# A change to a kernel

A Trainium2 kernel in raw Bass. Each change is traced through the code before it is run; then its result is given, and at the end why.

## The inputs

From the reference program:

~~~python
kernel_name = 'mk_perceiver_d2_seqx_r8_5d47d2'
~~~

The reference program's inputs, by name, type and shape:

~~~text
x: float32 [2, 128, 256]
ctx_2048: float32 [2, 2048, 256]
itok_BxS_0_1023: int32 [2, 128]
L0_xattn_W_kvc: float32 [256, 64]
L0_xattn_W_dq: float32 [256, 96]
L0_xattn_W_uq: float32 [96, 2048]
L0_xattn_W_qr: float32 [96, 1024]
L0_xattn_W_uk: float32 [64, 2048]
L0_xattn_W_kr: float32 [64, 64]
L0_xattn_W_uv: float32 [64, 2048]
L0_xattn_W_o: float32 [2048, 256]
L0_attn_W_in: float32 [1024, 256]
L0_attn_conv_w: float32 [512, 4]
L0_attn_conv_b: float32 [512]
L0_attn_W_x: float32 [160, 512]
L0_attn_W_dt: float32 [512, 128]
L0_attn_b_dt: float32 [512]
L0_attn_A_log: float32 [512, 16]
L0_attn_Dp: float32 [512]
L0_attn_W_out: float32 [256, 512]
L0_ffn_W1: float32 [1024, 256]
L0_ffn_W2: float32 [256, 1024]
L1_xattn_Wq: float32 [256, 256]
L1_xattn_bq: float32 [256]
L1_xattn_Wkv: float32 [256, 512]
L1_xattn_bkv: float32 [512]
L1_xattn_Wp: float32 [256, 256]
L1_xattn_bp: float32 [256]
L1_attn_weight_qkv: float32 [768, 256]
L1_attn_weight_out: float32 [256, 256]
L1_ffn_router_weight: float32 [8, 256]
L1_ffn_sh_gate: float32 [1024, 256]
L1_ffn_sh_up: float32 [1024, 256]
L1_ffn_sh_down: float32 [256, 1024]
L1_ffn_r_gate: float32 [128, 256]
L1_ffn_r_up: float32 [128, 256]
L1_ffn_r_down: float32 [256, 128]
~~~

## The kernel

This version passes the check below. Parts that the changes do not touch are left out, as marked.

~~~python
from contextlib import ExitStack
import concourse.bass as bass
from concourse import mybir
ALU = mybir.AluOpType
ACT = mybir.ActivationFunctionType
AX = mybir.AxisListType
F32 = mybir.dt.float32
BF16 = mybir.dt.bfloat16
F16 = mybir.dt.float16
U8 = mybir.dt.uint8
I32 = mybir.dt.int32
P = 128
B, L, D = 2, 128, 256
T = B * L
CH = D // P
NKEY = 2048
KEYS = B * NKEY
EPS = 1e-5
NEG = -1e30
MAGIC = 12582912.0
H = 16
HD, KVC, QC, R = 128, 64, 96, 64
# ... lines 23 to 30 left out
DI, DS, DC, DR = 512, 16, 4, 128
ET = DI // P
# ... lines 33 to 35 left out
HW = D // H
PAIRS = H // 2
PR = 2 * 3 * HW
CK = 512
CT = CK // P
NC = KEYS // CK
KT = KEYS // P
QMAX = 127.0
LN255 = 5.541263545158426
E = 8
CST = 530
# ... lines 47 to 62 left out
        self.engine, self.semaphore, self.n, self.off = engine, semaphore, 0, 0
# ... lines 64 to 67 left out
def perceiver_kernel(nc, x_d, seg_d, segrep_d, ctx_d, rope_d, cst_d, w0a_d, w0q_d, w0b_d, w1_d, w2_d, w3_d, out_d):
    with ExitStack() as ctx:
        def sb(name, shape, dt=F32):
            return ctx.enter_context(nc.sbuf_tensor(name, shape, dt))
        def sem(name):
            return ctx.enter_context(nc.semaphore(name))
        def dram(name, shape, dt):
            return nc.dram_tensor(name, shape, dt).ap()
        ps = ctx.enter_context(nc.psum_tensor("ps", [P, 8, 512], F32))
        cst = sb("cst", [P, CST])
        ident, qcos, qsin = cst[:, 0:128], cst[:, 128:256], cst[:, 256:384]
        ones, negdiag, jidx = cst[:, 384:512], cst[:, 512:520], cst[:, 520:529]
        identb = sb("identb", [P, P], BF16)
        xres = sb("xres", [P, B, D])
# ... lines 82 to 89 left out
        vrow = sb("vrow", [P, PAIRS, KT * 2 * HW], F16)
        arena = sb("arena", [P, ARENA])
        at = [0]
        def phase(start=0):
            at[0] = start
        def take(shape, dt=F32, rows=P):
            n = 1
            for s in shape:
                n *= s
            words = n if dt in (F32, I32) else (n + 1) // 2 if dt in (BF16, F16) else n // 4
            a = arena[0:rows, at[0]:at[0] + words]
            at[0] += words
            assert at[0] <= ARENA, (at[0], ARENA)
            if dt != F32:
                a = a.bitcast(dt)
            if len(shape) > 1:
                names = "abcd"[:len(shape)]
                a = a.rearrange(f"p ({' '.join(names)}) -> p {' '.join(names)}",
                                **{k: s for k, s in zip(names[1:], shape[1:])})
            return a
# ... lines 110 to 170 left out
        w_x = part(ET * (DR + 2 * DS)).rearrange("p (c n) -> p c n", c=ET)
        w_dt = part(DI)
# ... lines 173 to 177 left out
        b_k, b_v = part(D), part(CH)
# ... lines 179 to 181 left out
        zT = take([ET * T])
        acc = take([ET, T])
        th = take([ET * T])
        xc = take([ET * T])
        dtT = take([T])
        bcT = take([T], rows=2 * DS)
# ... lines 188 to 192 left out
        hst = take([2, ET * T])
        hc = take([2, ET, T])
        bc = take([2, 2, T])
        w2_at = at[0]
        w2 = take([W2])
        cx = take([CT, D])
        cT = take([CH, CK])
        kmx = take([CT * H])
        ksc = take([CT * H])
        krs = take([CT * H])
        vq_at = at[0]
        kb = take([CT, D])
# ... lines 205 to 214 stand in the diff
        vqb = take([CH, KEYS], BF16)
        w_f1 = w2[:, 0:CH * FF].rearrange("p (c n) -> p c n", c=CH)
        w_f2 = w2[:, CH * FF:CH * FF + FT * D].rearrange("p (c n) -> p c n", c=FT)
        phase()
        hq = take([FT, T])
        aT = take([FT, T])
        assert at[0] <= w2_at
        phase()
# ... lines 223 to 228 stand in the diff
        oall = take([PAIRS, 4, HW])
        zall = take([PAIRS, 4])
# ... lines 231 to 235 left out
        zs = take([2, 2, 4])
        tail_at = at[0]
# ... lines 238 to 243 stand in the diff
        qrs = take([B * H])
        q3 = take([B * H, 3, HW], BF16)
        phase(tail_at)
# ... lines 247 to 261 left out
        tz = take([B])
        comb = take([B])
# ... lines 264 to 270 stand in the diff
        w_p = take([CH, D])
        b_p = take([D])
        w3a = at[0] - w3_at
# ... lines 274 to 278 left out
        w_rt = take([CH, E])
# ... lines 280 to 287 stand in the diff
        ld_segg = sem("ld_segg")
        ld_w0a = sem("ld_w0a")
# ... lines 290 to 294 left out
        kc_sb = sem("kc_sb")
        st_kv = sem("st_kv")
# ... lines 297 to 321 stand in the diff
        st_out = sem("st_out")
        half = sem("half")
        ln_var = sem("ln_var")
        ln_rstd = sem("ln_rstd")
        idx_ready = sem("idx_ready")
# ... lines 327 to 338 stand in the diff
        p8_set = sem("p8_set")
        mx_ready = sem("mx_ready")
# ... lines 341 to 359 left out
        pt_tr = sem("pt_tr")
        pt_sb = sem("pt_sb")
# ... lines 362 to 386 stand in the diff
        ptr_sb = [sem(f"ptr_sb{k}") for k in range(2)]
        on_cols = sem("on_cols")
# ... lines 389 to 403 left out
        sc_ps = sem("sc_ps")
        probs = sem("probs")
# ... lines 406 to 420 stand in the diff
        qkv_used = sem("qkv_used")
        moe_out = sem("moe_out")
        act_chain = sem("act_chain")
        kt_scr = dram("kt_scr", (PR, PAIRS, KEYS), BF16)
        kv_scr = dram("kv_scr", (T, WIN, KVC), F32)
        bc_scr = dram("bc_scr", (DS, 2, T), F32)
        def bank(k, at_, n, row=0, rows=P):
            return ps[row:row + rows, k, at_:at_ + n]
        block = ctx.enter_context(nc.Block())
        @block.sync
        def _(sp):
            sp.dma_start(seg_i[:, :], seg_d).then_inc(ld_seg, 16)
            sp.dma_start(xres[:, :, :], x_d).then_inc(ld_x, 16)
            sp.dma_start(cst[:, :], cst_d).then_inc(ld_cst, 16)
# ... lines 435 to 442 left out
            sp.wait_ge(pe_step, WABS)
# ... lines 444 to 456 left out
            chunk(6)
            chunk(7)
# ... lines 459 to 473 stand in the diff
                                 .rearrange("p o t -> p (o t)")).then_inc(ld_b[s], 16)
                for s in range(2):
# ... lines 476 to 484 stand in the diff
            def pair(it, kk, n):
                sp.dma_start(kqs[:, kk, 0:KEYS], kt_scr[:, bass.ds(n, 1), :].rearrange("r o k -> r (o k)")).then_inc(ld_kqs[kk], 16)
                sp.dma_start(kqs[:, kk, KEYS:KEYS + 2 * T], qz[:, bass.ds(n, 1), :, :].rearrange("r o h t -> r (o h t)"))\
                  .then_inc(ld_kqs[kk], 16)
            def pair_values(it, kk, n):
                sp.dma_start(sqs[:, kk, :], sqa[:, bass.ds(n, 1), :].rearrange("q o n -> q (o n)")).then_inc(ld_sqs[kk], 16)
# ... lines 491 to 496 stand in the diff
                for kk in range(2):
                    sp.wait_ge(s_ps, 4 * (8 * it + 4 * kk + 4))
                    pair(it, kk, nxt[kk])
                    sp.wait_ge(ptr_used, 4 * (8 * it + 4 * kk + 4) + 4)
                    pair_values(it, kk, nxt[kk])
            sp.wait_ge(y_ready, 2)
            sp.dma_start(out_d, xres[:, :, :]).then_inc(st_out, 16)
            sp.wait_ge(st_out, 16)
        @block.gpsimd
        def _(pool):
            pool.memset(neghalf[:, :], -0.5).then_inc(half, 1)
            pool.wait_ge(half, 1)
# ... lines 509 to 528 left out
            for c in range(NC):
                b, k = c * B // NC, c % (NC // B)
# ... lines 531 to 533 left out
                if k > 1:
# ... lines 535 to 541 stand in the diff
                pool.tensor_tensor(dbx[:, s], u[:, :, :], bc[:, s, 0, :].unsqueeze(1).broadcast_to([P, ET, T]), ALU.mult)\
                    .then_inc(dbx_ready, 1)
            pool.nop().then_inc(dbx_ready, 2)
            pool.nop().then_inc(kq_ready, 1)
            wide = [P, CT * H, HW]
            def scaled(i):
                pool.wait_ge(krs_ready, i + 1)
                pool.tensor_tensor(tq[:, :, :], kb.rearrange("p t (h d) -> p (t h) d", h=H),
                                   krs.unsqueeze(2).broadcast_to(wide), ALU.mult).then_inc(tq_ready, 1)
# ... lines 551 to 559 stand in the diff
                input_of(i + 1, 1)
                scaled(i + 1)
            quantised(NC - 1)
            root(2)
            root(3)
            pool.wait_ge(pe_step, FF_OUT)
# ... lines 566 to 572 left out
            pool.nop().then_inc(hmask_ready, 1)
# ... lines 574 to 576 left out
            def exponent(it, j):
                u, kk = 8 * it + j, j // 4
                if j % 4 == 0:
                    pool.wait_ge(ld_sqs[kk], 16 * it + 16)
# ... lines 581 to 591 left out
        def _(act):
            link = Chain(act, act_chain)
            def columns(k):
                act.wait_ge(ln_tr, k + 1)
                act.activation(xnT.rearrange("p c t -> p (c t)"), bank(7, 0, 512), ACT.Copy).then_inc(ln_cols, 1)
# ... lines 597 to 600 left out
            half = R // 2
# ... lines 602 to 638 left out
            for n in range(6):
                act.wait_ge(kt_tr, n + 1)
                act.activation(kcat[:, n // 3, 3 * (n % 3):3 * (n % 3) + 3, :],
                               bank(4 + n % 2, 0, 3 * P).rearrange("p (j k) -> p j k", j=3), ACT.Copy).then_inc(kt_sb, 1)
            act.wait_ge(pe_step, WVO)
# ... lines 644 to 650 left out
            act.wait_ge(pe_step, MTR)
            act.activation(mT[:, :], bank(7, 8, B * CH), ACT.Copy, scale=1.0 / NKEY).then_inc(mtr_sb, 1)
            act.wait_ge(pe_step, MLAT)
            act.activation(kvm.rearrange("p (b g) k -> p b g k", b=B),
                           bank(7, 64, B * KVC, 0, 1).rearrange("p (b k) -> p b k", b=B).unsqueeze(2)
                           .broadcast_to([1, B, GB, KVC]), ACT.Copy).then_inc(kvm_ready, 1)
            for n in range(8):
                act.wait_ge(pt_tr, n + 1)
                act.activation(pT[0:GK1, 4 * n:4 * n + 4, :], bank(2 + n % 2, 0, 512, 0, GK1)
                               .rearrange("p (g r) -> p g r", g=4), ACT.Copy).then_inc(pt_sb, 1)
            columns(1)
            for m in range(4):
                act.wait_ge(xz, m + 1)
                if m < 2:
                    act.activation(xpad[:, 2 * m:2 * m + 2, :, DC - 1:LP], bank(m, 0, 512)
                                   .rearrange("p (t b l) -> p t b l", t=2, b=B), ACT.Copy).then_inc(xz_sb, 1)
                else:
                    act.activation(zT[:, (m - 2) * 512:(m - 1) * 512], bank(m, 0, 512), ACT.Copy).then_inc(xz_sb, 1)
# ... lines 669 to 676 stand in the diff
            act.wait_ge(dlin_ps, 1)
            link(act.activation(th[:, :], acc.rearrange("p t n -> p (t n)"), ACT.Abs))
            link(act.activation(th[:, :], th[:, :], ACT.Exp, scale=-1.0))
            act.activation(th[:, :], th[:, :], ACT.Ln, bias=1.0).then_inc(sp_ln, 1)
            act.wait_ge(aneg_ready, 1)
            act.wait_ge(delta_ready, 1)
            def decay(i, s):
                act.wait_ge(h_ready, 2 * i + s + 1)
                for t in range(ET):
                    ins = act.activation(dA[:, s, t, :].rearrange("p (b l) -> p b l", b=B)[:, :, 1:L],
# ... lines 687 to 700 stand in the diff
                    act.activation(vT[:, m, bass.ds(CK * i, CK)], bank(m, 0, CK), ACT.Identity, bias=b_v[:, m:m + 1])\
                       .then_inc(v_sb, 1)
            def first_part(i):
                act.wait_ge(kq_ready, i + 2)
                act.wait_ge(ktc_tr, 4 * i + 1)
                act.activation(k3.rearrange("k t h a d -> k (t h) a d")[:, :, 0, :], kq[:, :, :], ACT.Copy).then_inc(k_hi, 1)
            def second_part(i):
                act.wait_ge(r1_ready, i + 1)
                act.activation(k3.rearrange("k t h a d -> k (t h) a d")[:, :, 1, :], r1[:, :, :], ACT.Copy).then_inc(k_hi, 1)
            def key_columns(i):
                for n in (0, 2):
                    act.wait_ge(ktc_tr, 4 * i + n + 2)
                    if n == 0:
                        act.wait_ge(kt_stored, 16 * i + 16)
                    act.activation(ktc[:, 2 * n:2 * n + 2, :].rearrange("p a k -> p (a k)"),
                                   bank(4 + n % 2, 0, 512, 0, PR).bitcast(BF16), ACT.Copy).then_inc(ktc_sb[0], 1)
            def keys_out(i):
                act.wait_ge(ktc_sb[0], 2 * i + 3)
                act.wait_ge(ktc_sb[1], 2 * i + 3)
# ... lines 720 to 726 stand in the diff
                context_columns(i + 1)
                first_part(i)
                decay(i + 1, 1)
                second_part(i)
# ... lines 731 to 756 stand in the diff
                    act.wait_ge(nb_ready, u + 1)
                    act.wait_ge(t_ps, 4 * u + 4)
                    if j % 4 == 0:
                        act.wait_ge(ld_sqs[kk], 16 * it + 16)
                        act.wait_ge(o_read, 2 * it + j // 4 + 1)
                keys = slice(half * KEYS // 2, (half + 1) * KEYS // 2)
                out8 = p8[:, j % 2, half * KEYS:(half + 1) * KEYS].rearrange("q (n w a e) -> q n a w e", w=P, a=2, e=2)
                act.activation(out8[:, :, :, :, 0], s_sb[:, j % 2, keys].rearrange("q (n a w) -> q n a w", a=2, w=P), ACT.Exp,
                               bias=nb[:, j % 2:j % 2 + 1], scale=sqs[:, kk, j % 4:j % 4 + 1],
                               accum_out=zs[:, kk, half, j % 4:j % 4 + 1]).then_inc(p_ready, 1)
# ... lines 767 to 777 left out
            act.nop().then_inc(ptr_sb[1], 2)
            act.nop().then_inc(p_ready, 4)
# ... lines 780 to 788 left out
            act.wait_ge(pe_step, ON_TR)
            for c in range(CH):
                act.activation(onT[:, c, :], bank(4, c * T, T), ACT.Copy, scale=vsc[:, c:c + 1]).then_inc(on_cols, 1)
            columns(4)
            act.wait_ge(pe_step, QKV)
            act.activation(q1[:, :], bank(2, 0, D), ACT.Copy, scale=HW ** -0.5).then_inc(q1_sb, 1)
# ... lines 795 to 808 left out
        def _(dve):
# ... lines 810 to 892 left out
            for b in range(B):
# ... lines 894 to 897 left out
                dve.tensor_tensor(s, s, m.unsqueeze(2).broadcast_to([P, GB, GK1]), ALU.mult).then_inc(probs, 1)
# ... lines 899 to 902 left out
            dve.wait_ge(pe_step, MLA_OUT)
# ... lines 904 to 910 left out
            for k in range(DC):
                for t in range(ET):
                    if k == 0 and t % 2 == 0:
                        dve.wait_ge(xz_sb, t // 2 + 1)
# ... lines 915 to 923 left out
            acc_f = acc.rearrange("p t n -> p (t n)")
            dve.wait_ge(xc_tanh, 1)
            link(dve.scalar_tensor_tensor(out=xc[:, :], in0=th[:, :], scalar=1.0, in1=acc_f, op0=ALU.add, op1=ALU.mult))
# ... lines 927 to 932 stand in the diff
            ins.then_inc(dlin_ps, 1)
            dve.wait_ge(sp_ln, 1)
            delta_f, u_f = delta.rearrange("p t n -> p (t n)"), u.rearrange("p t n -> p (t n)")
            dve.scalar_tensor_tensor(out=delta_f, in0=acc_f, scalar=0.0, in1=th[:, :], op0=ALU.max, op1=ALU.add)\
               .then_inc(delta_ready, 1)
            dve.wait_ge(delta_ready, 1)
            dve.tensor_tensor(u_f, delta_f, xc[:, :], ALU.mult).then_inc(u_ready, 1)
# ... lines 940 to 949 stand in the diff
                dve.tensor_tensor_scan(hst[:, s, :], dA[:, s].rearrange("p t n -> p (t n)"),
                                       dbx[:, s].rearrange("p t n -> p (t n)"), 0.0, ALU.mult, ALU.add).then_inc(h_ready, 1)
                dve.wait_ge(h_ready, 2 * i + s + 3)
                dve.wait_ge(hc_used, 2 * i + s + 1)
                dve.wait_ge(ld_c[s], 16 * i + 16)
# ... lines 955 to 971 stand in the diff
                dve.tensor_scalar(tq_f, tq_f, MAGIC - QMAX, MAGIC, ALU.max, ALU.subtract).then_inc(k_int, 1)
            def second_part(i):
                dve.wait_ge(k_hi, 2 * i + 1)
                dve.tensor_tensor(r1[:, :, :], kq[:, :, :], k3v[:, :, 0, :], ALU.subtract).then_inc(r1_ready, 1)
            def third_part(i):
# ... lines 977 to 982 stand in the diff
                    if n == 1:
                        dve.wait_ge(kt_stored, 16 * i + 16)
# ... lines 985 to 991 stand in the diff
                integers(i)
# ... lines 993 to 998 stand in the diff
            assert link.n == start + KV_LINKS
# ... lines 1000 to 1036 stand in the diff
            link(dve.tensor_tensor(qb.rearrange("p (b h) d -> p b (h d)", b=B), bank(0, 0, 512).rearrange("p (b d) -> p b d", b=B),
                                   b_q.unsqueeze(1).broadcast_to([P, B, D]), ALU.add))
            link(dve.tensor_reduce(qmx[:, :], qb, AX.X, ALU.max, apply_absolute_value=True))
            link(dve.tensor_scalar(qsc[:, :], qmx[:, :], HW ** -0.5 / QMAX, 1e-8, ALU.mult, ALU.max))
            link(dve.reciprocal(qrs[:, :], qsc[:, :]))
            link(dve.scalar_tensor_tensor(out=qb, in0=qb, scalar=HW ** -0.5, in1=qrs.unsqueeze(2).broadcast_to([P, B * H, HW]),
# ... lines 1043 to 1050 left out
            dve.wait_ge(pe_step, Q_TR)
# ... lines 1052 to 1058 left out
            dve.nop().then_inc(ptr_sb[0], 2)
            dve.nop().then_inc(s_read, 2)
            dve.nop().then_inc(o_read, 2)
            def maxima(it, j, c):
# ... lines 1063 to 1069 left out
                if c == 3:
                    dve.wait_ge(s_read, 4 * u + 6)
                    dve.tensor_reduce(mx1[:, j % 2:j % 2 + 1], mxs[:, j % 2, :], AX.X, ALU.max).then_inc(mx_ready, 1)
# ... lines 1073 to 1156 left out
        def _(pe):
            def columns(k):
                pe.wait_ge(ln_rows, 2 * (k + 1))
                for c in range(CH):
                    for b in range(B):
                        mm = pe.transpose(bank(7, c * T + b * L, P), xn[:, b, c * P:(c + 1) * P], ident)
                mm.then_inc(ln_tr, 1)
# ... lines 1164 to 1285 left out
            columns(1)
            pe.wait_ge(ld_w1, 16)
            pe.wait_ge(ln_cols, 2)
            for m in range(2 * ET):
                for c in range(CH):
                    mm = pe.matmul(bank(m // 2, (m % 2) * T, T), w_in[:, c, m * P:(m + 1) * P], xnT[:, c, :],
# ... lines 1292 to 1320 stand in the diff
            pe.nop().then_inc(hc_used, 2)
            def turned(i):
                pe.wait_ge(ld_cx, 16 * i + 16)
                pe.wait_ge(v_sb, 2 * i + 2)
                for t in range(CT):
                    for c in range(CH):
                        mm = pe.transpose(bank(c, t * P, P), cx[:, t, c * P:(c + 1) * P], ident)
                mm.then_inc(cx_tr, 1)
            def keys(i):
                pe.wait_ge(cT_sb, 2 * i + 2)
                pe.wait_ge(kb_sb, 2 * i + 2)
                for t in range(CT):
                    for c in range(CH):
                        mm = pe.matmul(bank(2 + t // 2, (t % 2) * D, D), cT[:, c, t * P:(t + 1) * P], w_kv[:, c, 0:D],
                                       start=(c == 0), stop=(c == CH - 1))
                    if t % 2:
                        mm.then_inc(k_ps, 1)
            def values_of(i, m):
                for c in range(CH):
# ... lines 1340 to 1345 stand in the diff
                    pe.wait_ge(ktc_sb[n % 2], 2 * i + n // 2 + 1)
                    for o in range(2):
                        p = 2 * n + o
                        for t in range(CT):
# ... lines 1350 to 1359 stand in the diff
                keys(i + 1)
                key_columns(i, 0)
                values_of(i + 1, 0)
                key_columns(i, 1)
                values_of(i + 1, 1)
# ... lines 1365 to 1384 stand in the diff
                for t in range(ET):
# ... lines 1386 to 1395 stand in the diff
                    mm = pe.matmul(bank(m // 2, (m % 2) * T, T), w_f1[:, c, m * P:(m + 1) * P], xnT[:, c, :],
                                   start=(c == 0), stop=(c == CH - 1))
# ... lines 1398 to 1403 stand in the diff
                                   start=(m == 0), stop=(m == FT - 1))
            mm.then_inc(pe_step, 1)
            columns(3)
            pe.wait_ge(ln_cols, 4)
            pe.wait_ge(ld_w3a, 16)
            for b in range(B):
                for c in range(CH):
# ... lines 1411 to 1416 stand in the diff
                    dst = bank(1 + b, 0, 512, 0, PR).bitcast(BF16)[:, p * P:(p + 1) * P]
                    mm = pe.transpose(dst, q3[:, b * H + 2 * p:b * H + 2 * p + 2].rearrange("q h a d -> q (h a d)"), identb[:, :])
            mm.then_inc(pe_step, 1)
            pe.wait_ge(qz_ready, 2)
            pe.nop().then_inc(ptr_used, 4)
            pe.nop().then_inc(t_ps, 8)
            def scores(it, j, c):
                u, kk = 8 * it + j, j // 4
                if j % 4 == 0 and c == 0:
                    pe.wait_ge(ld_kqs[kk], 32 * it + 32)
# ... lines 1427 to 1444 left out
            def weighted(it, j, c):
                u, kk = 8 * it + j, j // 4
                pe.wait_ge(ptr_sb[c % 2], 2 * u + c // 2 + 3)
                if j % 4 == 0 and c == 0:
                    pe.wait_ge(ld_vss[kk], 16 * it + 16)
# ... lines 1450 to 1464 left out
                    elif j:
                        weighted(*unit(it, j - 1), c + 2)
# ... lines 1467 to 1472 stand in the diff
                    turn(it, j)
            for j in range(1, 8):
# ... lines 1475 to 1535 left out
def constants():
    import numpy as np
    half = R // 2
# ... lines 1539 to 1542 left out
    cst = np.zeros((P, CST), np.float32)
# ... lines 1544 to 1551 left out
def kernel(**inputs):
# ... lines 1553 to 1587 left out
    w2 = np.concatenate([rows(a["L0_ffn_W1"].T), rows(a["L0_ffn_W2"].T)], 1)
    def beside(s, r):
        return np.concatenate([rows(s).reshape(P, CH, -1), rows(r).reshape(P, CH, -1)], 2).reshape(P, -1)
    w3 = np.concatenate([
# ... lines 1592 to 1597 left out
    cst, rope = constants()
# ... lines 1599 to 1612 left out
~~~

## The check

Each version is built for the chip and then run in the instruction-level simulator with its race detector on. The run must end, and the outputs must be finite and agree with the reference within bounds. A version can fail by a data race, a semaphore race, a deadlock, NaN or inf, wrong values, a read of memory that it has not written, or a refusal by the build. The simulator fills memory that was never written with NaN and refuses most reads of bytes that still belong to an earlier tile. The race detector takes semaphore waits and drains, with what follows from them, as order. Queue order serves between TensorE's matmuls and transposes, except in the row-tile case below; on another engine it does not order a compute instruction's write after an earlier compute instruction's read, whatever the distance. It also counts as data races, when nothing orders them, two engines on one PSUM bank and 32-partition quadrant, reads included; two matmuls from different row tiles of one tiling mode into one bank and quadrant; and two Pool instructions in which different Q7 cores both read or both write the same 16 partitions, the cores being counted from each operand's start partition. A wait on an engine's compute instruction covers its earlier compute instructions. Most reads of SBUF or PSUM bytes last written under another tensor's name are refused, padding included.

## Change 1, to the kernel above

~~~diff
--- before.py
+++ after.py
@@ -205,10 +205,11 @@
         tq = take([CT * H, HW])
         kq = take([CT * H, HW])
         r1 = take([CT * H, HW])
+        k3_at = at[0]
         k3 = take([CT, H, 3, HW], BF16)
         ktc = take([PAIRS, CK], BF16, rows=PR)
         vT = take([CH, KEYS])
-        vmx = take([CH])
+        vmx = take([CH, NC + 1])
         vsc = sb("vsc", [P, CH])
         vrs = take([CH])
         phase(vq_at)
@@ -223,6 +224,7 @@
         kqs = take([2, KEYS + 2 * T], BF16, rows=PR)
         vss = take([2, KT * 2 * HW], F16)
         sqs = take([2, 8])
+        s_at = at[0]
         s_sb = take([2, KEYS])
         p8 = take([2, KEYS * 2], U8)
         ptr = take([4, 1024], F16)
@@ -238,6 +240,7 @@
         qz = take([PAIRS, 2, T], BF16, rows=PR)
         sqa = take([PAIRS, 8])
         hmask = take([2], rows=PR)
+        phase(s_at)
         qb = take([B * H, HW])
         qmx = take([B * H])
         qsc = take([B * H])
@@ -264,7 +267,8 @@
         tg = take([2, T])
         ga = take([2, T])
         hT = take([FT + 1, T])
-        w3_at = max(at[0], tail_at + 3100)
+        assert at[0] <= k3_at
+        w3_at = k3_at
         phase(w3_at)
         w_q = take([CH, D])
         b_q = take([D])
@@ -280,8 +284,8 @@
         assert at[0] == w3_at + W3, (at[0] - w3_at, W3)
         w3 = arena[:, w3_at:w3_at + W3]
         pe_step = sem("pe_step")
-        (WABS, QLAT, WVO, MTR, MLAT, MLA_OUT, DBC, DLIN, Y_DONE, MIX_OUT, FF_OUT, Q_PS, Q_TR, ON_TR, X_OUT,
-         QKV, OA_TR, SA_OUT, LOGITS) = range(1, 20)
+        (WABS, QLAT, WVO, MTR, MLAT, MLA_OUT, DBC, DLIN, MIX_OUT, FF_OUT, Q_PS, Q_TR, ON_TR, X_OUT, QKV,
+         OA_TR, SA_OUT, LOGITS) = range(1, 19)
         ld_seg = sem("ld_seg")
         ld_x = sem("ld_x")
         ld_cst = sem("ld_cst")
@@ -297,25 +301,27 @@
         ld_kvg = sem("ld_kvg")
         ld_w1 = sem("ld_w1")
         kvm_ready = sem("kvm_ready")
-        dt_sb = sem("dt_sb")
-        st_bc = sem("st_bc")
         mla_done = sem("mla_done")
-        ld_w2 = sem("ld_w2")
         cx_tr = sem("cx_tr")
         ld_cx = sem("ld_cx")
         dbx_ready = sem("dbx_ready")
         ld_b = [sem(f"ld_b{k}") for k in range(2)]
         hc_made = sem("hc_made")
         ld_c = [sem(f"ld_c{k}") for k in range(2)]
-        vr_sb = sem("vr_sb")
+        ld_w2 = sem("ld_w2")
+        dt_sb = sem("dt_sb")
+        st_bc = sem("st_bc")
+        ktc_tr = sem("ktc_tr")
+        ld_w3a = sem("ld_w3a")
+        vq_ready = sem("vq_ready")
         kt_stored = sem("kt_stored")
-        ld_w3a = sem("ld_w3a")
         ld_w3b = sem("ld_w3b")
         qz_ready = sem("qz_ready")
         sqa_ready = sem("sqa_ready")
         ld_kqs = [sem(f"ld_kqs{k}") for k in range(2)]
         ld_sqs = [sem(f"ld_sqs{k}") for k in range(2)]
         ld_vss = [sem(f"ld_vss{k}") for k in range(2)]
+        vr_sb = sem("vr_sb")
         s_ps = sem("s_ps")
         ptr_used = sem("ptr_used")
         y_ready = sem("y_ready")
@@ -327,12 +333,12 @@
         got_rows = [sem(f"got_rows{k}") for k in range(2)]
         rq_ready = sem("rq_ready")
         qr_sb = sem("qr_sb")
-        u_ready = sem("u_ready")
         h_ready = sem("h_ready")
         kq_ready = sem("kq_ready")
         krs_ready = sem("krs_ready")
         tq_ready = sem("tq_ready")
         k_int = sem("k_int")
+        u_ready = sem("u_ready")
         hmask_set = sem("hmask_set")
         hmask_ready = sem("hmask_ready")
         ln255_set = sem("ln255_set")
@@ -362,25 +368,24 @@
         xz = sem("xz")
         xz_sb = sem("xz_sb")
         aneg_ready = sem("aneg_ready")
+        v_sb = sem("v_sb")
+        ktc_sb = [sem(f"ktc_sb{k}") for k in range(2)]
+        v_ps = sem("v_ps")
+        cT_sb = sem("cT_sb")
         conv = sem("conv")
         xc_tanh = sem("xc_tanh")
+        z_tanh = sem("z_tanh")
         dlin_ps = sem("dlin_ps")
         sp_ln = sem("sp_ln")
         delta_ready = sem("delta_ready")
         dA_ready = sem("dA_ready")
-        v_sb = sem("v_sb")
-        ktc_sb = [sem(f"ktc_sb{k}") for k in range(2)]
-        v_ps = sem("v_ps")
-        cT_sb = sem("cT_sb")
-        ktc_tr = sem("ktc_tr")
         k_hi = sem("k_hi")
         r1_ready = sem("r1_ready")
+        v_round = sem("v_round")
         vsc_ready = sem("vsc_ready")
-        v_round = sem("v_round")
-        z_tanh = sem("z_tanh")
-        vr_tr = sem("vr_tr")
         ff_q = sem("ff_q")
         ff_a = sem("ff_a")
+        vr_tr = sem("vr_tr")
         t_ps = sem("t_ps")
         o_read = sem("o_read")
         p_ready = sem("p_ready")
@@ -406,15 +411,17 @@
         pv0 = sem("pv0")
         ot_sb = sem("ot_sb")
         xc_ready = sem("xc_ready")
+        kb_sb = sem("kb_sb")
+        k_ps = sem("k_ps")
         skip = sem("skip")
-        kb_sb = sem("kb_sb")
         hc_used = sem("hc_used")
-        k_ps = sem("k_ps")
         k3_ready = sem("k3_ready")
+        vmx_made = sem("vmx_made")
         gated = sem("gated")
-        vq_ready = sem("vq_ready")
         mix_add = sem("mix_add")
         ff_h = sem("ff_h")
+        vq_clip = sem("vq_clip")
+        ff_add = sem("ff_add")
         q3_ready = sem("q3_ready")
         s_read = sem("s_read")
         on_rows = sem("on_rows")
@@ -459,15 +466,11 @@
             sp.dma_start(w1[:, :], w1_d).then_inc(ld_w1, 16)
             sp.wait_ge(kvm_ready, 1)
             sp.dma_start(kvg[GK:GK1, :, :], kvm[:, :, :]).then_inc(ld_kvg, 16)
-            sp.wait_ge(dt_sb, 2)
-            sp.dma_start(bc_scr.rearrange("s a t -> a s t"), bcT[0:2 * DS, :]).then_inc(st_bc, 16)
-            sp.wait_ge(st_bc, 16)
             sp.wait_ge(mla_done, 1)
-            sp.dma_start(w2[:, :], w2_d).then_inc(ld_w2, 16)
-            with sp.Fori(0, NC) as i:
-                key0, states = sp.snap(i * CK), [sp.snap(2 * i + s) for s in range(2)]
+            def context(i, key0):
                 sp.wait_ge(cx_tr, i + 1)
                 sp.dma_start(cx[:, :, :], ctx_d[bass.ds(key0, CK), :].rearrange("(p t) d -> p t d", t=CT)).then_inc(ld_cx, 16)
+            def inputs(i, states):
                 for s in range(2):
                     sp.wait_ge(dbx_ready, 2 * i + s + 1)
                     sp.dma_start(bc[:, s, 0], bc_scr[bass.ds(states[s], 1), 0, :].partition_broadcast(P)
@@ -476,9 +479,20 @@
                     sp.wait_ge(hc_made, 2 * i + s + 1)
                     sp.dma_start(bc[:, s, 1], bc_scr[bass.ds(states[s], 1), 1, :].partition_broadcast(P)
                                  .rearrange("p o t -> p (o t)")).then_inc(ld_c[s], 16)
-            sp.wait_ge(vr_sb, 8)
+            context(0, 0)
+            sp.dma_start(w2[:, :], w2_d).then_inc(ld_w2, 16)
+            sp.wait_ge(dt_sb, 2)
+            sp.dma_start(bc_scr.rearrange("s a t -> a s t"), bcT[0:2 * DS, :]).then_inc(st_bc, 16)
+            sp.wait_ge(st_bc, 16)
+            with sp.Fori(0, NC - 1) as i:
+                key0, states = sp.snap(i * CK + CK), [sp.snap(2 * i + s) for s in range(2)]
+                inputs(i, states)
+                context(i + 1, key0)
+            inputs(NC - 1, [2 * (NC - 1) + s for s in range(2)])
+            sp.wait_ge(ktc_tr, 4 * NC + 1)
+            sp.dma_start(w3[:, 0:w3a], w3_d[:, 0:w3a]).then_inc(ld_w3a, 16)
+            sp.wait_ge(vq_ready, 4)
             sp.wait_ge(kt_stored, 16 * NC + 16)
-            sp.dma_start(w3[:, 0:w3a], w3_d[:, 0:w3a]).then_inc(ld_w3a, 16)
             sp.dma_start(w3[:, w3a:W3], w3_d[:, w3a:W3]).then_inc(ld_w3b, 16)
             sp.wait_ge(qz_ready, 2)
             sp.wait_ge(sqa_ready, 1)
@@ -491,6 +505,8 @@
                 sp.dma_start(vss[:, kk, :], vrow[:, bass.ds(n, 1), :].rearrange("k o n -> k (o n)")).then_inc(ld_vss[kk], 16)
             for kk in range(2):
                 pair(0, kk, kk)
+            sp.wait_ge(vr_sb, 8)
+            for kk in range(2):
                 pair_values(0, kk, kk)
             with sp.Fori(0, 3) as it:
                 nxt = [sp.snap(2 * it + 2 + kk) for kk in range(2)]
@@ -535,7 +551,6 @@
                     pool.wait_ge(csum, adds(c) - 1)
                 pool.tensor_tensor(csums[:, b], cs[:, 0] if k == 1 else csums[:, b], cs[:, c % 2], ALU.add).then_inc(csum, 1)
             root(1)
-            pool.wait_ge(u_ready, 1)
             def input_of(i, s):
                 pool.wait_ge(ld_b[s], 16 * i + 16)
                 pool.wait_ge(h_ready, 2 * i + s + 1)
@@ -551,9 +566,10 @@
             def quantised(i):
                 pool.wait_ge(k_int, i + 1)
                 pool.tensor_tensor(kq[:, :, :], tq[:, :, :], ksc.unsqueeze(2).broadcast_to(wide), ALU.mult).then_inc(kq_ready, 1)
+            scaled(0)
+            pool.wait_ge(u_ready, 1)
             input_of(0, 0)
             input_of(0, 1)
-            scaled(0)
             with pool.Fori(0, NC - 1) as i:
                 input_of(i + 1, 0)
                 quantised(i)
@@ -669,8 +685,18 @@
             act.wait_ge(ld_w1, 16)
             link(act.activation(aneg[:, :, :], a_log, ACT.Exp))
             act.activation(aneg[:, :, :], aneg[:, :, :], ACT.Copy, scale=-1.0).then_inc(aneg_ready, 1)
+            act.nop().then_inc(v_sb, 2)
+            act.nop().then_inc(ktc_sb[0], 1)
+            act.nop().then_inc(kt_stored, 16)
+            def context_columns(i):
+                act.wait_ge(cx_tr, i + 2)
+                act.wait_ge(v_ps, 2 * i + 2)
+                for c in range(CH):
+                    act.activation(cT[:, c, :], bank(c, 0, CK), ACT.Copy).then_inc(cT_sb, 1)
+            context_columns(0)
             act.wait_ge(conv, 1)
             act.activation(th[:, :], acc.rearrange("p t n -> p (t n)"), ACT.Tanh, scale=0.5).then_inc(xc_tanh, 1)
+            act.activation(hst[:, 0, :], zT[:, :], ACT.Tanh, scale=0.5).then_inc(z_tanh, 1)
             act.wait_ge(pe_step, DBC)
             act.activation(dtT[:, :], bank(4, 0, T), ACT.Copy).then_inc(dt_sb, 1)
             act.activation(bcT[0:2 * DS, :], bank(4, T, T, 0, 2 * DS), ACT.Copy).then_inc(dt_sb, 1)
@@ -687,14 +713,6 @@
                                          delta[:, t, :].rearrange("p (b l) -> p b l", b=B)[:, :, 1:L], ACT.Exp,
                                          scale=aneg[:, t, bass.ds(2 * i + s, 1)])
                 ins.then_inc(dA_ready, 1)
-            act.nop().then_inc(v_sb, 2)
-            act.nop().then_inc(ktc_sb[0], 1)
-            act.nop().then_inc(kt_stored, 16)
-            def context_columns(i):
-                act.wait_ge(cx_tr, i + 2)
-                act.wait_ge(v_ps, 2 * i + 2)
-                for c in range(CH):
-                    act.activation(cT[:, c, :], bank(c, 0, CK), ACT.Copy).then_inc(cT_sb, 1)
             def values_of(i):
                 for m in range(CH):
                     act.wait_ge(v_ps, 2 * i + m + 3)
@@ -720,7 +738,6 @@
                 act.dma_start(kt_scr[:, :, bass.ds(i * CK, CK)], ktc[:, :, :]).then_inc(kt_stored, 16)
             decay(0, 0)
             decay(0, 1)
-            context_columns(0)
             values_of(0)
             with act.Fori(0, NC - 1) as i:
                 decay(i + 1, 0)
@@ -731,26 +748,30 @@
                 key_columns(i)
                 values_of(i + 1)
                 keys_out(i)
+            def rounded(n):
+                v = vT[:, n // 2, (n % 2) * KEYS // 2:(n % 2 + 1) * KEYS // 2]
+                act.activation(v, v, ACT.Identity, bias=cst[:, 529:530], scale=vrs[:, n // 2:n // 2 + 1]).then_inc(v_round, 1)
             first_part(NC - 1)
             second_part(NC - 1)
+            act.wait_ge(vsc_ready, 1)
+            rounded(0)
             key_columns(NC - 1)
+            rounded(1)
+            columns(2)
             keys_out(NC - 1)
-            act.wait_ge(vsc_ready, 1)
-            for m in range(CH):
-                act.activation(vT[:, m, :], vT[:, m, :], ACT.Identity, bias=cst[:, 529:530], scale=vrs[:, m:m + 1]).then_inc(v_round, 1)
-            act.activation(th[:, :], zT[:, :], ACT.Tanh, scale=0.5).then_inc(z_tanh, 1)
-            for n in range(8):
-                m, q = n // 4, n % 4
-                act.wait_ge(vr_tr, n + 1)
-                act.activation(vrow.rearrange("k p (t n) -> k t p n", n=2 * HW)[:, 8 * q:8 * q + 8, 4 * m:4 * m + 4, :],
-                               bank(n % 2, 0, 512).bitcast(BF16).rearrange("k (t p n) -> k t p n", t=8, p=4), ACT.Copy)\
-                   .then_inc(vr_sb, 1)
-            columns(2)
+            rounded(2)
+            rounded(3)
             for n in range(4):
                 act.wait_ge(ff_q, n + 1)
                 act.activation(aT[:, 2 * n:2 * n + 2, :], hq[:, 2 * n:2 * n + 2, :], ACT.Gelu_apprx_tanh, scale=0.1)\
                    .then_inc(ff_a, 1)
             columns(3)
+            for n in range(8):
+                m, q = n // 4, n % 4
+                act.wait_ge(vr_tr, n + 1)
+                act.activation(vrow.rearrange("k p (t n) -> k t p n", n=2 * HW)[:, 8 * q:8 * q + 8, 4 * m:4 * m + 4, :],
+                               bank(5 + n % 2, 0, 512).bitcast(BF16).rearrange("k (t p n) -> k t p n", t=8, p=4), ACT.Copy)\
+                   .then_inc(vr_sb, 1)
             def probabilities(it, j, half):
                 u, kk = 8 * it + j, j // 4
                 if half == 0:
@@ -927,6 +948,24 @@
             dve.tensor_scalar(xc[:, :], xc[:, :], 0.5, None, ALU.mult).then_inc(xc_ready, 1)
             dve.wait_ge(xc_ready, 1)
             tq_f = tq.rearrange("p a b -> p (a b)")
+            dve.nop().then_inc(h_ready, 2)
+            dve.nop().then_inc(hc_made, 2)
+            dve.nop().then_inc(kb_sb, 2)
+            dve.nop().then_inc(ktc_sb[1], 1)
+            def scale_of(i):
+                dve.wait_ge(kq_ready, i + 1)
+                for n in range(2):
+                    dve.wait_ge(k_ps, 2 * i + n + 1)
+                    dve.tensor_tensor(kb[:, 2 * n:2 * n + 2, :], bank(2 + n, 0, 512).rearrange("p (t d) -> p t d", t=2),
+                                      b_k.unsqueeze(1).broadcast_to([P, 2, D]), ALU.add).then_inc(kb_sb, 1)
+                dve.wait_ge(kb_sb, 2 * i + 4)
+                link(dve.tensor_reduce(kmx[:, :], kb.rearrange("p t (h d) -> p (t h) d", h=H), AX.X, ALU.max,
+                                       apply_absolute_value=True))
+                link(dve.tensor_scalar(ksc[:, :], kmx[:, :], 1.0 / QMAX, 1e-8, ALU.mult, ALU.max))
+                dve.reciprocal(krs[:, :], ksc[:, :]).then_inc(krs_ready, 1)
+            scale_of(0)
+            dve.wait_ge(z_tanh, 1)
+            link(dve.scalar_tensor_tensor(out=zT[:, :], in0=hst[:, 0, :], scalar=1.0, in1=zT[:, :], op0=ALU.add, op1=ALU.mult))
             dve.wait_ge(pe_step, DLIN)
             for t in range(ET):
                 ins = dve.tensor_scalar(acc[:, t, :], bank(5 + t // 2, (t % 2) * T, T), b_dt[:, t:t + 1], None, ALU.add)
@@ -940,10 +979,6 @@
             for t in range(ET):
                 ins = dve.tensor_scalar(acc_f[:, t * T:(t + 1) * T], xc[:, t * T:(t + 1) * T], dskip[:, t:t + 1], None, ALU.mult)
             ins.then_inc(skip, 1)
-            dve.nop().then_inc(h_ready, 2)
-            dve.nop().then_inc(hc_made, 2)
-            dve.nop().then_inc(kb_sb, 2)
-            dve.nop().then_inc(ktc_sb[1], 1)
             def state(i, s):
                 dve.wait_ge(dA_ready, 2 * i + s + 1)
                 dve.wait_ge(dbx_ready, 2 * i + s + 3)
@@ -955,17 +990,6 @@
                 dve.tensor_tensor(hc[:, s], hst[:, s, :].rearrange("p (t n) -> p t n", t=ET),
                                   bc[:, s, 1, :].unsqueeze(1).broadcast_to([P, ET, T]), ALU.mult).then_inc(hc_made, 1)
             k3v = k3.rearrange("k t h a d -> k (t h) a d")
-            def scale_of(i):
-                dve.wait_ge(kq_ready, i + 1)
-                for n in range(2):
-                    dve.wait_ge(k_ps, 2 * i + n + 1)
-                    dve.tensor_tensor(kb[:, 2 * n:2 * n + 2, :], bank(2 + n, 0, 512).rearrange("p (t d) -> p t d", t=2),
-                                      b_k.unsqueeze(1).broadcast_to([P, 2, D]), ALU.add).then_inc(kb_sb, 1)
-                dve.wait_ge(kb_sb, 2 * i + 4)
-                link(dve.tensor_reduce(kmx[:, :], kb.rearrange("p t (h d) -> p (t h) d", h=H), AX.X, ALU.max,
-                                       apply_absolute_value=True))
-                link(dve.tensor_scalar(ksc[:, :], kmx[:, :], 1.0 / QMAX, 1e-8, ALU.mult, ALU.max))
-                dve.reciprocal(krs[:, :], ksc[:, :]).then_inc(krs_ready, 1)
             def integers(i):
                 dve.wait_ge(tq_ready, i + 1)
                 link(dve.tensor_scalar(tq_f, tq_f, MAGIC, MAGIC + QMAX, ALU.add, ALU.min))
@@ -977,6 +1001,10 @@
                 dve.wait_ge(r1_ready, i + 1)
                 dve.wait_ge(k_hi, 2 * i + 2)
                 dve.tensor_tensor(k3v[:, :, 2, :], r1[:, :, :], k3v[:, :, 1, :], ALU.subtract).then_inc(k3_ready, 1)
+            def largest(i):
+                dve.wait_ge(v_sb, 2 * i + 4)
+                dve.tensor_reduce(vmx[:, :, bass.ds(i, 1)], vT[:, :, bass.ds(CK * i, CK)], AX.X, ALU.max,
+                                  apply_absolute_value=True).then_inc(vmx_made, 1)
             def key_columns(i):
                 for n in (1, 3):
                     dve.wait_ge(ktc_tr, 4 * i + n + 2)
@@ -985,7 +1013,6 @@
                     dve.tensor_copy(ktc[:, 2 * n:2 * n + 2, :].rearrange("p a k -> p (a k)"),
                                     bank(4 + n % 2, 0, 512, 0, PR).bitcast(BF16)).then_inc(ktc_sb[1], 1)
             state(0, 0)
-            scale_of(0)
             start = link.n
             with dve.Fori(0, NC - 1) as i:
                 link.n, link.off = start, KV_LINKS * i
@@ -993,6 +1020,7 @@
                 state(i, 1)
                 second_part(i)
                 third_part(i)
+                largest(i)
                 scale_of(i + 1)
                 key_columns(i)
                 state(i + 1, 0)
@@ -1000,37 +1028,42 @@
             link.n, link.off = start + KV_LINKS * (NC - 1), 0
             integers(NC - 1)
             state(NC - 1, 1)
+            largest(NC - 1)
+            dve.wait_ge(vmx_made, NC)
+            link(dve.tensor_reduce(vmx[:, :, NC:NC + 1], vmx[:, :, 0:NC], AX.X, ALU.max))
+            link(dve.tensor_scalar(vsc[:, :], vmx[:, :, NC], 1.0 / QMAX, 1e-8, ALU.mult, ALU.max))
+            dve.reciprocal(vrs[:, :], vsc[:, :]).then_inc(vsc_ready, 1)
             second_part(NC - 1)
-            third_part(NC - 1)
-            key_columns(NC - 1)
-            dve.wait_ge(v_sb, 2 * NC + 2)
-            link(dve.tensor_reduce(vmx[:, :], vT[:, :, :], AX.X, ALU.max, apply_absolute_value=True))
-            link(dve.tensor_scalar(vsc[:, :], vmx[:, :], 1.0 / QMAX, 1e-8, ALU.mult, ALU.max))
-            dve.reciprocal(vrs[:, :], vsc[:, :]).then_inc(vsc_ready, 1)
-            dve.wait_ge(pe_step, Y_DONE)
-            dve.wait_ge(z_tanh, 1)
-            link(dve.scalar_tensor_tensor(out=zT[:, :], in0=th[:, :], scalar=1.0, in1=zT[:, :], op0=ALU.add, op1=ALU.mult))
+            dve.wait_ge(hc_used, 2 * NC + 2)
             for n in range(2):
                 ins = dve.scalar_tensor_tensor(out=acc_f[:, n * 512:(n + 1) * 512], in0=bank(6 + n, 0, 512), scalar=0.5,
                                                in1=zT[:, n * 512:(n + 1) * 512], op0=ALU.mult, op1=ALU.mult)
             ins.then_inc(gated, 1)
-            dve.wait_ge(v_round, 2)
-            v_f = vT.rearrange("p c k -> p (c k)")
-            link(dve.tensor_scalar(v_f, v_f, MAGIC + QMAX, MAGIC - QMAX, ALU.min, ALU.max))
-            dve.tensor_scalar(vqb.rearrange("p c k -> p (c k)"), v_f, MAGIC, None, ALU.subtract).then_inc(vq_ready, 1)
+            third_part(NC - 1)
             dve.wait_ge(pe_step, MIX_OUT)
             dve.tensor_tensor(xres[:, :, :], bank(2, 0, 512).rearrange("p (b d) -> p b d", b=B), xres[:, :, :], ALU.add)\
                .then_inc(mix_add, 1)
             dve.wait_ge(mix_add, 1)
+            def integer_values(n):
+                half = slice((n % 2) * KEYS // 2, (n % 2 + 1) * KEYS // 2)
+                dve.wait_ge(v_round, n + 1)
+                dve.tensor_scalar(vqb[:, n // 2, half], vT[:, n // 2, half], MAGIC, QMAX, ALU.subtract, ALU.min).then_inc(vq_ready, 1)
             normalise(2)
+            key_columns(NC - 1)
             for n in range(4):
+                integer_values(n)
                 h2 = hq[:, 2 * n:2 * n + 2, :].rearrange("p m t -> p (m t)")
                 dve.wait_ge(ff_h, n + 1)
                 link(dve.tensor_scalar(h2, bank(n, 0, 512), 10.0, 32767.0, ALU.mult, ALU.min))
                 link(dve.tensor_scalar(h2, h2, -32768.0, MAGIC, ALU.max, ALU.add))
                 dve.tensor_scalar(h2, h2, MAGIC, None, ALU.subtract).then_inc(ff_q, 1)
+            dve.wait_ge(vq_ready, 4)
+            for m in range(CH):
+                dve.tensor_scalar(vqb[:, m, :], vqb[:, m, :], -QMAX, None, ALU.max).then_inc(vq_clip, 1)
             dve.wait_ge(pe_step, FF_OUT)
-            link(dve.tensor_tensor(xres[:, :, :], bank(4, 0, 512).rearrange("p (b d) -> p b d", b=B), xres[:, :, :], ALU.add))
+            dve.tensor_tensor(xres[:, :, :], bank(4, 0, 512).rearrange("p (b d) -> p b d", b=B), xres[:, :, :], ALU.add)\
+               .then_inc(ff_add, 1)
+            dve.wait_ge(ff_add, 1)
             normalise(3)
             dve.wait_ge(ld_w3a, 16)
             dve.wait_ge(pe_step, Q_PS)
@@ -1292,29 +1325,6 @@
                                    start=(c == 0), stop=(c == CH - 1))
                 if m % 2:
                     mm.then_inc(xz, 1)
-            pe.wait_ge(xc_ready, 1)
-            for c in range(ET):
-                pe.matmul(bank(4, 0, T), w_x[:, c, 0:DR], xc[:, c * T:(c + 1) * T], start=(c == 0), stop=(c == ET - 1))
-            for c in range(ET):
-                mm = pe.matmul(bank(4, T, T, 0, 2 * DS), w_x[:, c, DR:DR + 2 * DS], xc[:, c * T:(c + 1) * T],
-                               start=(c == 0), stop=(c == ET - 1))
-            mm.then_inc(pe_step, 1)
-            pe.wait_ge(dt_sb, 1)
-            for t in range(ET):
-                mm = pe.matmul(bank(5 + t // 2, (t % 2) * T, T), w_dt[:, t * P:(t + 1) * P], dtT[:, :], start=True, stop=True)
-            mm.then_inc(pe_step, 1)
-            pe.wait_ge(skip, 1)
-            for n in range(2):
-                pe.matmul(bank(6 + n, 0, 512), ident, acc.rearrange("p t n -> p (t n)")[:, n * 512:(n + 1) * 512],
-                          start=True, stop=True)
-            pe.wait_ge(xz_sb, 4)
-            pe.wait_ge(dt_sb, 2)
-            def state(i, s):
-                pe.wait_ge(hc_made, 2 * i + s + 3)
-                for n in range(2):
-                    mm = pe.matmul(bank(6 + n, 0, 512), ident, hc[:, s].rearrange("p t n -> p (t n)")[:, n * 512:(n + 1) * 512],
-                                   start=False, stop=True, skip_group_check=True)
-                mm.then_inc(hc_used, 1)
             pe.nop().then_inc(cx_tr, 1)
             pe.nop().then_inc(v_ps, 2)
             pe.nop().then_inc(ktc_tr, 1)
@@ -1340,6 +1350,33 @@
                     mm = pe.matmul(bank(m, 0, CK), w_kv[:, c, D + m * P:D + (m + 1) * P], cT[:, c, :],
                                    start=(c == 0), stop=(c == CH - 1))
                 mm.then_inc(v_ps, 1)
+            pe.wait_ge(xz_sb, 4)
+            turned(0)
+            keys(0)
+            pe.wait_ge(xc_ready, 1)
+            for c in range(ET):
+                pe.matmul(bank(4, 0, T), w_x[:, c, 0:DR], xc[:, c * T:(c + 1) * T], start=(c == 0), stop=(c == ET - 1))
+            for c in range(ET):
+                mm = pe.matmul(bank(4, T, T, 0, 2 * DS), w_x[:, c, DR:DR + 2 * DS], xc[:, c * T:(c + 1) * T],
+                               start=(c == 0), stop=(c == ET - 1))
+            mm.then_inc(pe_step, 1)
+            pe.wait_ge(dt_sb, 1)
+            for t in range(ET):
+                mm = pe.matmul(bank(5 + t // 2, (t % 2) * T, T), w_dt[:, t * P:(t + 1) * P], dtT[:, :], start=True, stop=True)
+            mm.then_inc(pe_step, 1)
+            values_of(0, 0)
+            values_of(0, 1)
+            pe.wait_ge(skip, 1)
+            for n in range(2):
+                pe.matmul(bank(6 + n, 0, 512), ident, acc.rearrange("p t n -> p (t n)")[:, n * 512:(n + 1) * 512],
+                          start=True, stop=True)
+            pe.wait_ge(dt_sb, 2)
+            def state(i, s):
+                pe.wait_ge(hc_made, 2 * i + s + 3)
+                for n in range(2):
+                    mm = pe.matmul(bank(6 + n, 0, 512), ident, hc[:, s].rearrange("p t n -> p (t n)")[:, n * 512:(n + 1) * 512],
+                                   start=False, stop=True, skip_group_check=True)
+                mm.then_inc(hc_used, 1)
             def key_columns(i, half):
                 pe.wait_ge(k3_ready, i + 1)
                 for n in (2 * half, 2 * half + 1):
@@ -1350,10 +1387,6 @@
                             dst = bank(4 + n % 2, 0, 512, 0, PR).bitcast(BF16)[:, (o * CT + t) * P:(o * CT + t + 1) * P]
                             mm = pe.transpose(dst, k3[:, t, 2 * p:2 * p + 2].rearrange("k h a d -> k (h a d)"), identb[:, :])
                     mm.then_inc(ktc_tr, 1)
-            turned(0)
-            keys(0)
-            values_of(0, 0)
-            values_of(0, 1)
             with pe.Fori(0, NC - 1) as i:
                 turned(i + 1)
                 state(i, 0)
@@ -1365,20 +1398,6 @@
                 state(i, 1)
             state(NC - 1, 0)
             state(NC - 1, 1)
-            key_columns(NC - 1, 0)
-            key_columns(NC - 1, 1)
-            pe.nop().then_inc(pe_step, 1)
-            for n in range(8):
-                m, q = n // 4, n % 4
-                pe.wait_ge(vq_ready, 1)
-                if n >= 2:
-                    pe.wait_ge(vr_sb, n - 1)
-                else:
-                    pe.wait_ge(v_sb, 2 * NC + 2)
-                for t in range(8):
-                    k = (8 * q + t) * P
-                    mm = pe.transpose(bank(n % 2, 0, 512).bitcast(BF16)[:, t * P:(t + 1) * P], vqb[:, m, k:k + P], identb[:, :])
-                mm.then_inc(vr_tr, 1)
             pe.wait_ge(gated, 1)
             pe.wait_ge(kb_sb, 2 * NC + 2)
             for b in range(B):
@@ -1386,10 +1405,12 @@
                     mm = pe.matmul(bank(2, b * D, D), acc[:, t, b * L:(b + 1) * L], w_out[:, t, :],
                                    start=(t == 0), stop=(t == ET - 1))
             mm.then_inc(pe_step, 1)
+            key_columns(NC - 1, 0)
+            key_columns(NC - 1, 1)
             columns(2)
             pe.wait_ge(ln_cols, 3)
             pe.wait_ge(ld_w2, 16)
-            pe.wait_ge(vr_sb, 8)
+            pe.wait_ge(v_sb, 2 * NC + 2)
             pe.wait_ge(mix_add, 1)
             for m in range(FT):
                 for c in range(CH):
@@ -1398,6 +1419,7 @@
                 if m % 2:
                     mm.then_inc(ff_h, 1)
             pe.wait_ge(ff_a, 4)
+            pe.wait_ge(ktc_sb[0], 2 * NC + 1)
             for b in range(B):
                 for m in range(FT):
                     mm = pe.matmul(bank(4, b * D, D), aT[:, m, b * L:(b + 1) * L], w_f2[:, m, :],
@@ -1411,6 +1433,17 @@
                     mm = pe.matmul(bank(0, b * D, D), xnT[:, c, b * L:(b + 1) * L], w_q[:, c, :],
                                    start=(c == 0), stop=(c == CH - 1))
             mm.then_inc(pe_step, 1)
+            for n in range(8):
+                m, q = n // 4, n % 4
+                pe.wait_ge(vq_clip, m + 1)
+                if n >= 2:
+                    pe.wait_ge(vr_sb, n - 1)
+                else:
+                    pe.wait_ge(ff_add, 1)
+                for t in range(8):
+                    k = (8 * q + t) * P
+                    mm = pe.transpose(bank(5 + n % 2, 0, 512).bitcast(BF16)[:, t * P:(t + 1) * P], vqb[:, m, k:k + P], identb[:, :])
+                mm.then_inc(vr_tr, 1)
             pe.wait_ge(q3_ready, 1)
             for b in range(B):
                 for p in range(PAIRS):
@@ -1467,6 +1500,7 @@
             for j in range(2):
                 for c in range(4):
                     scores(0, j, c)
+            pe.wait_ge(vr_sb, 8)
             turn(0, 0)
             with pe.Fori(0, UNITS // 8 - 1) as it:
                 for j in range(1, 9):
~~~

### Trace

1. The diff, hunk by hunk.
   - Layout: `k3_at`; `vmx` grows to [2, 9]; `s_at`; `qb`..`q3` move to `s_at`; `w3_at = k3_at`, with an assert.
   - Semaphores: `Y_DONE` goes; declarations move; `vmx_made`, `vq_clip` and `ff_add` are new.
   - SP: `context`/`inputs` split, chunk 0 early, w3a after `ktc_tr` 33, w3b after `vq_ready` 4 and `kt_stored` 144, `vr_sb` wait moved.
   - Pool: `scaled(0)` precedes `u_ready`.
   - ACT: early nops and `context_columns(0)`; z tanh into `hst[:, 0]`; `rounded` by halves; V copies from banks 5/6 after FF.
   - DVE: early `scale_of(0)` and z gate, `largest(i)`, reordered tail, split clip.
   - PE: chunk 0 before DBC, `values_of(0)` after DLIN, MIX before the last keys, V transposes after Q into banks 5/6, `vr_sb` 8 before `turn(0, 0)`.

2. Sizes. HW=16, NC=8, ET=4. `kb`, `tq`, `kq`, `r1` are 1024 words each, 4096 together; `vqb` is 2·4096 bf16 = 4096 words, so it ends at `k3_at`. `k3` is 4·16·48/2 = 1536 words. w3a is `w_q` 512 + `b_q` 256 + `w_p` 512 + `b_p` 256 = 1536, exactly `k3`. w3b starts on `ktc` (2048 words), then `vT` (8192). The `<= k3_at` assert and ARENA involve left-out lines, and growth is 64 bytes.

3. Does startup deadlock? SP needs `cx_tr` 1 (PE nop) and loads cx 0. PE passes `xz_sb` 4, and `turned(0)` needs `v_sb` 2 (ACT nop) and gives `cx_tr` 2. ACT makes cT after `v_ps` 2 (nop). `keys(0)` takes `cT_sb` 2 and `kb_sb` 2; the DVE nop for the latter follows xc, which needs ACT's `xc_tanh`, issued after `context_columns(0)`. That chain never waits for keys. `scale_of(0)` then gets `kq_ready` 1 and `k_ps` 1, 2. No cycle.

4. Are the early writes safe in memory and PSUM? Banks 0–3 held xz and ACT's copies are covered by `xz_sb` 4. `values_of(0)` rewrites banks 0/1 after `cT_sb` 2. Bank 4 for DBC and banks 5/6 for DLIN are disjoint from these; the skip matmul in bank 6 waits for `skip`, after DVE's read. The early cT, kb and hst writes follow `mla_done` through `ld_cx` and `cx_tr`.

5. ACT writes zT and later reads it for the tanh: is that same-engine read ordered? `context_columns(0)` lies between and waits for `cx_tr` 2, which PE produced after `xz_sb` 4. DVE reads `hst[:, 0]` after `z_tanh`, and its `link` orders the later scan write and zT use. Scale 0.5 and gate (tanh+1)·z are unchanged.

6. SP loop. Trip 0: inputs(0) needs dbx 1, 2 and hc_made 1, 2, all nops; then cx 1. Trip 2: inputs(2) needs `hc_made` 6, from DVE `state(1, 1)`, which needs `hc_used` 4 (PE trip 0) and `dbx_ready` 6 (Pool trip 0). None needs cx 3. Last: inputs(7) needs `hc_made` 16 and `dbx_ready` 16, from `state(6, 1)` and `input_of(6, 1)`. It runs. On Pool, `scaled(0)` needs only `krs_ready` 1.

7. `largest(i)` waits for `v_sb` 2i+4: i=0 gives 4, i=3 gives 10, i=7 gives 18 = 2+16. Columns 0..7 are read after `vmx_made` 8, column 8 after a link. The output [P, 2, 1] keeps the reduced axis and has the right element count. KV links per trip stay unchanged, since `largest` makes none. ACT rounds vT only after `vsc_ready`, so all maxima reads have ended.

8. Does the last chunk lock? DVE: integers(7), state(7, 1), largest(7), vrs, second_part, `hc_used` 18 (2+16), gate, third_part, MIX_OUT. PE runs both last states without new needs, then takes `gated`, `kb_sb` 18, MIX, keys. ACT takes `r1_ready` 8, then `vsc_ready`, then keys. PE's n=3 needs `ktc_sb[1]` 16, which DVE gives after normalise(2); that depends on Pool's root(2), not on PE columns(2). ACT's copy at n=0 gives `ktc_sb[0]` 16. `keys_out(7)` needs 17 of each, and both totals are 1+16.

9. Overlays in the tail. `vqb` is written after DVE's last key copies. Pool's kb read is covered by `tq_ready`, its tq read by `kq_ready` and then `k_hi`, and DVE's own r1 read by `k3_ready` through PE's `ktc_tr`. w3a waits for `ktc_tr` 33 = 1+32, after every read of k3. w3b waits for the fourth vT read and the eighth key store.

10. Values: scaling and magic rounding stay; DVE subtracts MAGIC, caps at 127, then clips at −127 after `vq_ready` 4. Integers up to 128 are exact in bf16, so moving the lower clip changes nothing. PE's `vq_clip` m+1 covers channel m.

11. Tail banks. The gate reads 6/7 after `hc_used` 18; PE's columns(2) in bank 7 follows `gated`. FF in 0/1 waits for `v_sb` 18, bank 2 for `mix_add`, bank 3 is covered by `kb_sb` 18. FF_OUT in bank 4 has `ktc_sb[0]` 17, ACT's last read. V transposes in 5/6 wait for `ff_add`, which follows DVE's bank 5 and 6 reads; reuse waits for `vr_sb` n−1. The banks of `scores` are left out; `vr_sb` 8 stands before the first turn. With four chunks of 1024 columns, banks 0–3 would fit, but the printed lines do not settle it.

12. `qb`..`q3` now lie under `s_sb`. Is a read still pending when scores are stored? The first score needs `ld_kqs`, which SP issues after `qz_ready` 2 and `sqa_ready`. Their producers are left out, yet those are the uses of q3 and qsc. kqs overwrites hq/aT only after FF. vss and sqs wait for `vr_sb` 8 too.

13. `pe_step` loses one increment and one name, so later numbers match. `ff_add` is waited before normalise(3). The Trainium skill's page "VectorE: DVE Perf Modes" says same-engine read-after-write needs a semaphore, and the moved reads have one. The riskiest new access is w3a over k3, closed by `sp.wait_ge(ktc_tr, 4 * NC + 1)`. What remains is the unseen space assert and the score banks. The forecast is a pass.

Verdict before the run: it passes the check (chance of passing: 80 in 100).

### Result

The version passed the check.

## Why change 1 passed

A near version failed with a data race:

~~~text
PsumBankConflict: PSUM bank conflict (core 0): DVE READ(ps) and the earlier PE WRITE(ps) both use PSUM bank 6, partitions 0-31, and nothing orders them: the earlier instruction is PE instruction #775 and engine DVE is only synchronized with PE instructions through #772.
Prior Instruction I-2840 :  PE Matmult wait:S[hc_made]>=18 out=[dt.float32@ps_set+3072:[[4096, 128], [1, 512]]] in=[dt.float32@arena_set+14936:[[40400, 128], [1, 512]], dt.float32@cst_set:[[530, 128], [1, 128]]] start_tensor_calc=False stop_tensor_calc=True tile_size=(128, 128) tile_position=(0, 0) 
[cut]
~~~

From that version to this one:

~~~diff
--- before.py
+++ after.py
@@ -285,6 +285,6 @@
         w3 = arena[:, w3_at:w3_at + W3]
         pe_step = sem("pe_step")
-        (WABS, QLAT, WVO, MTR, MLAT, MLA_OUT, DBC, DLIN, Y_DONE, MIX_OUT, FF_OUT, Q_PS, Q_TR, ON_TR, X_OUT,
-         QKV, OA_TR, SA_OUT, LOGITS) = range(1, 20)
+        (WABS, QLAT, WVO, MTR, MLAT, MLA_OUT, DBC, DLIN, MIX_OUT, FF_OUT, Q_PS, Q_TR, ON_TR, X_OUT, QKV,
+         OA_TR, SA_OUT, LOGITS) = range(1, 19)
         ld_seg = sem("ld_seg")
         ld_x = sem("ld_x")
@@ -771,5 +771,5 @@
                 act.wait_ge(vr_tr, n + 1)
                 act.activation(vrow.rearrange("k p (t n) -> k t p n", n=2 * HW)[:, 8 * q:8 * q + 8, 4 * m:4 * m + 4, :],
-                               bank(3 + n % 2, 0, 512).bitcast(BF16).rearrange("k (t p n) -> k t p n", t=8, p=4), ACT.Copy)\
+                               bank(5 + n % 2, 0, 512).bitcast(BF16).rearrange("k (t p n) -> k t p n", t=8, p=4), ACT.Copy)\
                    .then_inc(vr_sb, 1)
             def probabilities(it, j, half):
@@ -1035,5 +1035,5 @@
             dve.reciprocal(vrs[:, :], vsc[:, :]).then_inc(vsc_ready, 1)
             second_part(NC - 1)
-            dve.wait_ge(pe_step, Y_DONE)
+            dve.wait_ge(hc_used, 2 * NC + 2)
             for n in range(2):
                 ins = dve.scalar_tensor_tensor(out=acc_f[:, n * 512:(n + 1) * 512], in0=bank(6 + n, 0, 512), scalar=0.5,
@@ -1399,5 +1399,4 @@
             state(NC - 1, 0)
             state(NC - 1, 1)
-            pe.nop().then_inc(pe_step, 1)
             pe.wait_ge(gated, 1)
             pe.wait_ge(kb_sb, 2 * NC + 2)
@@ -1444,5 +1443,5 @@
                 for t in range(8):
                     k = (8 * q + t) * P
-                    mm = pe.transpose(bank(3 + n % 2, 0, 512).bitcast(BF16)[:, t * P:(t + 1) * P], vqb[:, m, k:k + P], identb[:, :])
+                    mm = pe.transpose(bank(5 + n % 2, 0, 512).bitcast(BF16)[:, t * P:(t + 1) * P], vqb[:, m, k:k + P], identb[:, :])
                 mm.then_inc(vr_tr, 1)
             pe.wait_ge(q3_ready, 1)
@@ -1502,4 +1501,5 @@
                 for c in range(4):
                     scores(0, j, c)
+            pe.wait_ge(vr_sb, 8)
             turn(0, 0)
             with pe.Fori(0, UNITS // 8 - 1) as it:
~~~

The easiest place to break is the gate on DVE, which reads `bank(6 + n, 0, 512)` right after the last state matmuls accumulate there. `dve.wait_ge(hc_used, 2 * NC + 2)` keeps it right. `hc_used` gets 2 from the nop and 1 from each of 16 `state` calls, so 18 arrives only with the last bank 7 matmul of `state(NC - 1, 1)`, whose increment is `mm.then_inc(hc_used, 1)`; a wait on it covers the bank 6 matmul before it.

The near version waited for `Y_DONE`, raised by `pe.nop().then_inc(pe_step, 1)`. Its message names PE #775, waiting `hc_made>=18`, which is 2·7+1+3: the bank 6 matmul of `state(7, 1)`. DVE was synchronized only through #772. The rule is in the Trainium skill's PSUM page: a trailing nop's increment can fire while the matmul is in flight, and the increment belongs on the matmul.

The kernel before the change also used that nop. There DVE had first passed `key_columns(NC - 1)`, whose wait for `ktc_tr` 33 is met by transposes issued after the states. Moving the gate ahead of those keys removed that cover. On the chip the near version is not run; the same page calls the sequence unsafe and such a collision an error.

The trace in hindsight. Steps 8 and 11 decided it: "`hc_used` 18 (2+16)" recounts correctly, and the gate in banks 6/7 follows it. Neither step says that this increment sits on a matmul while the removed `Y_DONE` one sat on a nop, which is the fault that the message reports. The repair also moved the V transposes from banks 3/4 to 5/6 and added `pe.wait_ge(vr_sb, 8)` before `turn(0, 0)`; the message says nothing of those lines, so whether the near version would also have failed there is not shown. Step 13 treats the lost `pe_step` increment as numbering alone and ranks w3a over `k3` as riskiest. The space assert, the score banks in step 11, the producers in step 12 and `root(2)` in step 8 rested on left-out lines or a guess; the pass settles that the build fits and that the simulator met no fault there.

To carry over. When a consumer on another engine is moved ahead of waits it used to follow, check whether its remaining semaphore is raised by the producing matmul or by a trailing nop, which, with no drain and no wait that covers the matmul before it, does not signal that the matmul completed.
